# Perceiver layer: masked cross-attention, clamped self-attention and expert-choice feed-forward

A Trainium2 kernel in Tile, and a series of changes to it. Each change is traced through the code, then its result is given.

The kernel runs one layer over four batches of 128 tokens with the residual stream held in `xs`. Cross-attention projects keys and values per 512-column block of `ctx_t`, adds the mask and side bias through `keyb`, takes a row maximum and `Exp` per head, transposes the probabilities on TensorE and accumulates the value product in `acc`. Self-attention repeats the pattern with clamped scores and no mask or row maximum, and the feed-forward part ranks tokens per expert, gathers 32 per batch by matmul, runs eight experts and scatters the results back by matmul. Until the experts run, TensorE writes PSUM through the tags `mm`, `tr` and `acc` (eight banks in all), VectorE and ScalarE drain it, and weights stream in by DMA into the slots of `wpool` and `fw`. The semaphores between engines and the reuse of slots are generated from each tile's reads and writes.

## The inputs

The reference program's inputs, by name, type and shape:

~~~text
x: float32 [4, 128, 512]
ctx_1024: float32 [4, 2048, 512]
fside_BxS2_0: float32 [4, 2048]
mask_BxS2_bk0: bool [4, 2048]
L0_xattn_Wq_w: float32 [512, 512]
L0_xattn_Wq_b: float32 [512]
L0_xattn_Wkv_w: float32 [1024, 512]
L0_xattn_Wkv_b: float32 [1024]
L0_xattn_out_w: float32 [512, 512]
L0_xattn_out_b: float32 [512]
L0_attn_Wq: float32 [512, 512]
L0_attn_bq: float32 [512]
L0_attn_Wk: float32 [512, 512]
L0_attn_bk: float32 [512]
L0_attn_Wv: float32 [512, 512]
L0_attn_bv: float32 [512]
L0_attn_Wo: float32 [512, 512]
L0_attn_bo: float32 [512]
L0_ffn_gate_w: float32 [512, 8]
L0_ffn_w1: float32 [8, 512, 2048]
L0_ffn_w2: float32 [8, 2048, 512]
~~~

## The kernel

This version passes the check below.

~~~python
from contextlib import ExitStack
import concourse.bass as bass
import concourse.tile as tile
from concourse import mybir
from concourse._compat import with_exitstack
from concourse.masks import make_identity
F32 = mybir.dt.float32
BF16 = mybir.dt.bfloat16
I32 = mybir.dt.int32
U8 = mybir.dt.uint8
AF = mybir.ActivationFunctionType
ALU = mybir.AluOpType
AX = mybir.AxisListType
PSUM = bass.MemoryType.PSUM
P = 128
B, S, D = 4, 128, 512
SK = 2048
H, DH = 16, 32
NE, FF = 8, 2048
CAP = 32
C = D // P
KB = SK // 512
LN_EPS = 1e-5
LO, HI = 1e-7, 1.0 - 1e-7
SCALE = DH**-0.5
MASKED = -3.0e38
FLOOR = -1.0e38
@with_exitstack
def perceiver_layer(
    ctx: ExitStack,
    tc: tile.TileContext,
    x,
    ctx_t,
    side,
    mask,
    xq_w,
    xk_w,
    xv_w,
    xo_w,
    xq_b,
    xk_b,
    xv_b,
    xo_b,
    aq_w,
    ak_w,
    av_w,
    ao_w,
    aq_b,
    ak_b,
    av_b,
    ao_b,
    gate_w,
    w1,
    w2,
    out,
):
    nc = tc.nc
    const = ctx.enter_context(tc.tile_pool(name="const", bufs=1))
    small = ctx.enter_context(tc.tile_pool(name="small", bufs=3))
    dram = ctx.enter_context(tc.tile_pool(name="dram", bufs=1, space=bass.MemoryType.DRAM))
    ident = const.tile([P, P], F32, name="ident")
    make_identity(nc, ident)
    ones = const.tile([P, P], F32, name="ones")
    nc.gpsimd.memset(ones, 1.0)
    earlier = const.tile([P, P], F32, name="earlier")
    nc.gpsimd.affine_select(
        out=earlier,
        in_=ones,
        compare_op=ALU.is_ge,
        fill=0.0,
        base=-1,
        pattern=[[-1, P]],
        channel_multiplier=1,
    )
    slot_i = const.tile([P, CAP], I32, name="slot_i")
    nc.gpsimd.iota(slot_i, pattern=[[1, CAP]], base=0, channel_multiplier=0)
    slot = const.tile([P, CAP], F32, name="slot")
    nc.vector.tensor_copy(slot, slot_i)
    eps = const.tile([P, 1], F32, name="eps")
    nc.gpsimd.memset(eps, LN_EPS)
    xs = const.tile([P, B, D], F32, name="xs")
    nc.sync.dma_start(out=xs, in_=x.rearrange("b t d -> t b d"))
    def columns(src, name):
        t = const.tile([P, C], F32, name=name)
        nc.scalar.dma_start(out=t, in_=src)
        return t
    def rows(src, name, pool=const):
        t = pool.tile([P, D], F32, name=name)
        nc.scalar.dma_start(out=t, in_=src.partition_broadcast(P))
        return t
    keyb_dram = dram.tile([B, SK], F32, name="keyb_dram")
    side_sb = const.tile([P, B * SK // P], F32, name="side_sb")
    mask_sb = const.tile([P, B * SK // P], U8, name="mask_sb")
    nc.scalar.dma_start(out=side_sb, in_=side.rearrange("b (p f) -> (b p) f", f=B * SK // P))
    nc.scalar.dma_start(out=mask_sb, in_=mask.rearrange("b (p f) -> (b p) f", f=B * SK // P))
    zeros = const.tile([P, B * SK // P], F32, name="zeros")
    nc.vector.memset(zeros, 0.0)
    pad = const.tile([P, B * SK // P], F32, name="pad")
    nc.vector.memset(pad, MASKED)
    nc.vector.copy_predicated(pad, mask_sb, zeros)
    nc.vector.tensor_add(side_sb, side_sb, pad)
    nc.scalar.dma_start(
        out=keyb_dram.rearrange("b (p f) -> (b p) f", f=B * SK // P), in_=side_sb
    )
    xq_bc = columns(xq_b, "xq_bc")
    xk_bc = columns(xk_b, "xk_bc")
    xk_bs = const.tile([P, C], F32, name="xk_bs")
    nc.vector.tensor_scalar_mul(xk_bs, xk_bc, SCALE)
    xv_br = rows(xv_b, "xv_br")
    xo_br = rows(xo_b, "xo_br")
    wpool = ctx.enter_context(tc.tile_pool(name="wpool", bufs=4))
    def weight(src, name):
        t = wpool.tile([P, C, D], F32, tag="w", name=name)
        nc.sync.dma_start(out=t, in_=src.rearrange("(c p) o -> p c o", p=P))
        return t
    def layer_norm(dst, src, name):
        stats = small.tile([P, nc.vector.BN_STATS_DIM], F32, tag="stats", name=f"st_{name}")
        nc.vector.bn_stats(stats, src)
        mv = small.tile([P, nc.vector.BN_AGGR_DIM], F32, tag="mv", name=f"mv_{name}")
        nc.vector.bn_aggr(mv, stats)
        rstd = small.tile([P, 1], F32, tag="rstd", name=f"rs_{name}")
        nc.scalar.activation(rstd, mv[:, 1:2], AF.Sqrt, bias=eps)
        nc.vector.reciprocal(rstd, rstd)
        nc.vector.tensor_scalar(
            dst, src, mv[:, 0:1], rstd, op0=ALU.subtract, op1=ALU.mult
        )
    def transpose_rows(dst, src, psum, name):
        pt = psum.tile([P, C, P], F32, tag="tr", name=f"tp_{name}", bufs=2)
        for c in range(C):
            nc.tensor.transpose(pt[:, c, :], src[:, c * P : (c + 1) * P], ident)
        nc.vector.tensor_copy(dst, pt)
    def project(psum, lhs, rhs, name):
        ps = psum.tile([P, D], F32, tag="mm", name=f"ps_{name}", bufs=4)
        for c in range(C):
            nc.tensor.matmul(ps, lhsT=lhs(c), rhs=rhs(c), start=(c == 0), stop=(c == C - 1))
        return ps
    attn_psum = tc.tile_pool(name="attn_psum", bufs=1, space=PSUM)
    psum = attn_psum.__enter__()
    with (
        tc.tile_pool(name="kv", bufs=4) as kv,
        tc.tile_pool(name="xa", bufs=2) as xa,
        tc.tile_pool(name="xa1", bufs=1) as xa1,
    ):
        w_q = weight(xq_w, "w_q")
        w_k = weight(xk_w, "w_k")
        w_v = weight(xv_w, "w_v")
        w_o = weight(xo_w, "w_o")
        xnt = xa.tile([P, C, B * S], F32, tag="in", name="xnt")
        for b in range(B):
            xn = small.tile([P, D], F32, tag="xn", name=f"xn_{b}", bufs=2)
            layer_norm(xn, xs[:, b, :], f"x{b}")
            transpose_rows(xnt[:, :, b * S : (b + 1) * S], xn, psum, f"x{b}")
        qt = xa1.tile([P, C, B * S], F32, name="qt")
        for c in range(C):
            ps = project(
                psum, lambda i: w_q[:, i, c * P : (c + 1) * P], lambda i: xnt[:, i, :], f"q{c}"
            )
            nc.scalar.activation(qt[:, c, :], ps, AF.Identity, bias=xq_bc[:, c : c + 1])
        for b in range(B):
            keyb = xa1.tile([P, SK], F32, tag="keyb", name=f"keyb_{b}")
            nc.scalar.dma_start(out=keyb, in_=keyb_dram[b].partition_broadcast(P))
            kt, vs = [], []
            for kb in range(KB):
                cx = xa.tile([P, C, 512], F32, tag="in", name=f"cx_{b}_{kb}")
                nc.sync.dma_start(
                    out=cx,
                    in_=ctx_t[b, :, kb * 512 : (kb + 1) * 512].rearrange("(c p) s -> p c s", p=P),
                )
                k_t = kv.tile([P, C, 512], F32, tag="kt", name=f"kt_{b}_{kb}")
                v_t = kv.tile([P, 4, D], F32, tag="vt", name=f"vt_{b}_{kb}")
                for c in range(C):
                    ps = project(
                        psum,
                        lambda i: w_k[:, i, c * P : (c + 1) * P],
                        lambda i: cx[:, i, :],
                        f"k{b}_{kb}_{c}",
                    )
                    nc.scalar.activation(
                        k_t[:, c, :], ps, AF.Identity, bias=xk_bs[:, c : c + 1], scale=SCALE
                    )
                for j in range(4):
                    ps = project(
                        psum,
                        lambda i: cx[:, i, j * P : (j + 1) * P],
                        lambda i: w_v[:, i, :],
                        f"v{b}_{kb}_{j}",
                    )
                    nc.vector.tensor_add(v_t[:, j, :], ps, xv_br)
                kt.append(k_t)
                vs.append(v_t)
            acc = psum.tile([P, H, DH], F32, tag="acc", name=f"acc_{b}", bufs=2)
            total = small.tile([P, H], F32, tag="total", name=f"total_{b}", bufs=2)
            for c in range(C):
                sc = [
                    xa.tile([P, SK], F32, tag="sc", name=f"sc_{b}_{c}_{r}", bufs=4)
                    for r in range(4)
                ]
                top = small.tile([P, 4, KB], F32, tag="top", name=f"top_{b}_{c}")
                for kb in range(KB):
                    for r in range(4):
                        rr = slice(r * DH, (r + 1) * DH)
                        ps = psum.tile([P, 512], F32, tag="mm", name=f"s_{b}_{c}_{kb}_{r}", bufs=4)
                        nc.tensor.matmul(
                            ps,
                            lhsT=qt[rr, c, b * S : (b + 1) * S],
                            rhs=kt[kb][rr, c, :],
                            start=True,
                            stop=True,
                        )
                        cols = slice(kb * 512, (kb + 1) * 512)
                        nc.vector.tensor_tensor_reduce(
                            out=sc[r][:, cols],
                            in0=ps,
                            in1=keyb[:, cols],
                            scale=1.0,
                            scalar=FLOOR,
                            op0=ALU.add,
                            op1=ALU.max,
                            accum_out=top[:, r, kb : kb + 1],
                        )
                ntop = small.tile([P, 4], F32, tag="ntop", name=f"ntop_{b}_{c}")
                nc.vector.tensor_reduce(ntop, top, AX.X, ALU.max, negate=True)
                for r in range(4):
                    h = 4 * c + r
                    nc.scalar.activation(
                        sc[r],
                        sc[r],
                        AF.Exp,
                        bias=ntop[:, r : r + 1],
                        accum_out=total[:, h : h + 1],
                    )
                    prob_t = xa.tile([P, SK // P, P], F32, tag="pt", name=f"pt_{b}_{h}")
                    for g in range(KB):
                        tp = psum.tile([P, 4, P], F32, tag="tr", name=f"tp_{b}_{h}_{g}", bufs=2)
                        for i in range(4):
                            k0 = (4 * g + i) * P
                            nc.tensor.transpose(tp[:, i, :], sc[r][:, k0 : k0 + P], ident)
                        if g % 2 == 0:
                            nc.vector.tensor_copy(prob_t[:, 4 * g : 4 * g + 4, :], tp)
                        else:
                            nc.scalar.copy(prob_t[:, 4 * g : 4 * g + 4, :], tp)
                    for kc in range(SK // P):
                        nc.tensor.matmul(
                            acc[:, h, :],
                            lhsT=prob_t[:, kc, :],
                            rhs=vs[kc // 4][:, kc % 4, h * DH : (h + 1) * DH],
                            start=(kc == 0),
                            stop=(kc == SK // P - 1),
                        )
            inv = small.tile([P, H], F32, tag="inv", name=f"inv_{b}", bufs=2)
            nc.vector.reciprocal(inv, total)
            att = small.tile([P, H, DH], F32, tag="xn", name=f"att_{b}", bufs=2)
            nc.vector.tensor_mul(att, acc, inv.unsqueeze(2).to_broadcast([P, H, DH]))
            att_t = small.tile([P, C, P], F32, tag="xn_t", name=f"att_t_{b}", bufs=2)
            transpose_rows(att_t, att.rearrange("p h d -> p (h d)"), psum, f"att{b}")
            ps = project(psum, lambda i: att_t[:, i, :], lambda i: w_o[:, i, :], f"o{b}")
            res = small.tile([P, D], F32, tag="res", name=f"res_{b}", bufs=2)
            nc.vector.tensor_add(res, ps, xo_br)
            nc.vector.tensor_add(xs[:, b, :], xs[:, b, :], res)
    fw = ctx.enter_context(tc.tile_pool(name="fw", bufs=10))
    def expert_weights(e):
        first, second = [], []
        for f in range(4):
            t = fw.tile([P, C, 512], F32, tag="fw", name=f"w1_{e}_{f}")
            nc.sync.dma_start(
                out=t,
                in_=w1[e, :, f * 512 : (f + 1) * 512].rearrange("(c p) f -> p c f", p=P),
            )
            first.append(t)
        for f in range(4):
            t = fw.tile([P, 4, D], F32, tag="fw", name=f"w2_{e}_{f}")
            nc.sync.dma_start(
                out=t,
                in_=w2[e, f * 512 : (f + 1) * 512, :].rearrange("(c p) d -> p c d", p=P),
            )
            second.append(t)
        return first, second
    with tc.tile_pool(name="sa", bufs=1) as sa:
        w_q = weight(aq_w, "a_wq")
        w_k = weight(ak_w, "a_wk")
        w_v = weight(av_w, "a_wv")
        w_o = weight(ao_w, "a_wo")
        aq_bc = columns(aq_b, "aq_bc")
        ak_bc = columns(ak_b, "ak_bc")
        av_br = rows(av_b, "av_br", sa)
        ao_br = rows(ao_b, "ao_br", sa)
        ahead = expert_weights(0)
        def clamp_nan(dst, y, name, scale=None):
            num = sa.tile([P, D], F32, tag="num", name=f"num_{name}", bufs=2)
            nc.vector.tensor_tensor(num, y, y, ALU.is_equal)
            low = sa.tile([P, D], F32, tag="low", name=f"low_{name}", bufs=2)
            if scale is None:
                nc.vector.tensor_scalar_max(low, y, LO)
            else:
                nc.vector.tensor_scalar(low, y, scale, LO, op0=ALU.mult, op1=ALU.max)
            nc.vector.scalar_tensor_tensor(dst, low, HI, num, op0=ALU.min, op1=ALU.mult)
        xnt = sa.tile([P, C, B * S], F32, name="a_xnt")
        for b in range(B):
            xn = small.tile([P, D], F32, tag="xn", name=f"a_xn_{b}", bufs=2)
            layer_norm(xn, xs[:, b, :], f"a{b}")
            transpose_rows(xnt[:, :, b * S : (b + 1) * S], xn, psum, f"a{b}")
        qt = sa.tile([P, C, B * S], F32, name="a_qt")
        kt = sa.tile([P, C, B * S], F32, name="a_kt")
        for dst, w, bias, scale, what in (
            (qt, w_q, aq_bc, SCALE, "q"),
            (kt, w_k, ak_bc, None, "k"),
        ):
            for c in range(C):
                ps = project(
                    psum,
                    lambda i: w[:, i, c * P : (c + 1) * P],
                    lambda i: xnt[:, i, :],
                    f"a{what}{c}",
                )
                y = sa.tile([P, D], F32, tag="y", name=f"y_{what}{c}", bufs=2)
                nc.scalar.activation(y, ps, AF.Identity, bias=bias[:, c : c + 1])
                clamp_nan(dst[:, c, :], y, f"{what}{c}", scale)
        vs = sa.tile([P, B, D], F32, name="a_v")
        for b in range(B):
            ps = project(
                psum, lambda i: xnt[:, i, b * S : (b + 1) * S], lambda i: w_v[:, i, :], f"av{b}"
            )
            y = sa.tile([P, D], F32, tag="y", name=f"y_v{b}", bufs=2)
            nc.vector.tensor_add(y, ps, av_br)
            clamp_nan(vs[:, b, :], y, f"v{b}")
        for b in range(B):
            bs = slice(b * S, (b + 1) * S)
            banks = [
                psum.tile([P, C, S], F32, tag="mm", name=f"a_s_{b}_{r}", bufs=4) for r in range(4)
            ]
            for c in range(C):
                for r in range(4):
                    rr = slice(r * DH, (r + 1) * DH)
                    nc.tensor.matmul(
                        banks[r][:, c, :],
                        lhsT=qt[rr, c, bs],
                        rhs=kt[rr, c, bs],
                        start=True,
                        stop=True,
                    )
            pr = sa.tile([P, 4, C, S], F32, tag="pr", name=f"pr_{b}")
            for r in range(4):
                nc.vector.tensor_scalar(
                    pr[:, r, :, :], banks[r], LO, HI, op0=ALU.max, op1=ALU.min
                )
            nc.scalar.activation(pr, pr, AF.Exp)
            total = small.tile([P, 4, C], F32, tag="total", name=f"a_total_{b}", bufs=2)
            nc.vector.tensor_reduce(total, pr, AX.X, ALU.add)
            inv = small.tile([P, 4, C], F32, tag="inv", name=f"a_inv_{b}", bufs=2)
            nc.vector.reciprocal(inv, total)
            nc.vector.tensor_mul(pr, pr, inv.unsqueeze(3).to_broadcast([P, 4, C, S]))
            prob_t = sa.tile([P, 4, C, S], F32, tag="prt", name=f"prt_{b}")
            for r in range(4):
                tp = psum.tile([P, C, S], F32, tag="tr", name=f"a_tp_{b}_{r}", bufs=2)
                for c in range(C):
                    nc.tensor.transpose(tp[:, c, :], pr[:, r, c, :], ident)
                nc.vector.tensor_scalar(
                    prob_t[:, r, :, :], tp, LO, HI, op0=ALU.max, op1=ALU.min
                )
            acc = psum.tile([P, H, DH], F32, tag="acc", name=f"a_acc_{b}", bufs=2)
            for h in range(H):
                nc.tensor.matmul(
                    acc[:, h, :],
                    lhsT=prob_t[:, h % 4, h // 4, :],
                    rhs=vs[:, b, h * DH : (h + 1) * DH],
                    start=True,
                    stop=True,
                )
            att = small.tile([P, D], F32, tag="xn", name=f"a_att_{b}", bufs=2)
            nc.vector.tensor_scalar(
                att, acc.rearrange("p h d -> p (h d)"), LO, HI, op0=ALU.max, op1=ALU.min
            )
            att_t = small.tile([P, C, P], F32, tag="xn_t", name=f"a_att_t_{b}", bufs=2)
            transpose_rows(att_t, att, psum, f"a_att{b}")
            ps = project(psum, lambda i: att_t[:, i, :], lambda i: w_o[:, i, :], f"ao{b}")
            y = sa.tile([P, D], F32, tag="y", name=f"y_o{b}", bufs=2)
            nc.vector.tensor_add(y, ps, ao_br)
            res = small.tile([P, D], F32, tag="res", name=f"a_res_{b}", bufs=2)
            clamp_nan(res, y, f"o{b}")
            nc.vector.tensor_add(xs[:, b, :], xs[:, b, :], res)
    fa = ctx.enter_context(tc.tile_pool(name="fa", bufs=1))
    gw = fa.tile([P, C, NE], F32, name="gw")
    nc.scalar.dma_start(out=gw, in_=gate_w)
    xin_t = fa.tile([P, C, NE, B, CAP], F32, name="xin_t")
    back = fa.tile([P, NE, B, CAP], F32, name="back")
    back_t = fa.tile([P, NE, S], F32, name="back_t")
    for b in range(B):
        xn = small.tile([P, D], F32, tag="xn", name=f"f_xn_{b}", bufs=2)
        layer_norm(xn, xs[:, b, :], f"f{b}")
        xn_t = small.tile([P, C, P], F32, tag="xn_t", name=f"f_xn_t_{b}", bufs=2)
        transpose_rows(xn_t, xn, psum, f"f{b}")
        ps = psum.tile([P, NE], F32, tag="mm", name=f"gate_{b}", bufs=4)
        for c in range(C):
            nc.tensor.matmul(
                ps, lhsT=xn_t[:, c, :], rhs=gw[:, c, :], start=(c == 0), stop=(c == C - 1)
            )
        ntop = small.tile([P, 1], F32, tag="g_ntop", name=f"g_ntop_{b}")
        nc.vector.tensor_reduce(ntop, ps, AX.X, ALU.max, negate=True)
        prob = small.tile([P, NE], F32, tag="g_prob", name=f"g_prob_{b}")
        total = small.tile([P, 1], F32, tag="g_total", name=f"g_total_{b}")
        nc.scalar.activation(prob, ps, AF.Exp, bias=ntop, accum_out=total)
        nc.vector.reciprocal(total, total)
        nc.vector.tensor_scalar_mul(prob, prob, total)
        diag = fa.tile([P, NE, S], F32, tag="diag", name=f"diag_{b}")
        nc.vector.tensor_mul(
            diag,
            prob.unsqueeze(2).to_broadcast([P, NE, S]),
            ident.unsqueeze(1).to_broadcast([P, NE, S]),
        )
        rank = small.tile([P, NE], F32, tag="rank", name=f"rank_{b}")
        for half in range(2):
            he = slice(4 * half, 4 * half + 4)
            every = psum.tile([P, 4, S], F32, tag="mm", name=f"every_{b}_{half}", bufs=4)
            nc.tensor.matmul(every, lhsT=ones, rhs=diag[:, he, :], start=True, stop=True)
            tmp = fa.tile([P, 4, S], F32, tag="tmp", name=f"tmp_{b}_{half}", bufs=2)
            nc.vector.tensor_mul(tmp, every, ident.unsqueeze(1).to_broadcast([P, 4, S]))
            own = small.tile([P, 4], F32, tag="own", name=f"own_{b}_{half}")
            nc.vector.tensor_reduce(own, tmp, AX.X, ALU.add)
            own_b = own.unsqueeze(2).to_broadcast([P, 4, S])
            ahead_of = fa.tile([P, 4, S], F32, tag="ahead_of", name=f"ahead_{b}_{half}", bufs=2)
            nc.vector.tensor_tensor(tmp, every, own_b, ALU.is_equal)
            nc.vector.tensor_tensor(ahead_of, every, own_b, ALU.is_gt)
            nc.gpsimd.tensor_mul(tmp, tmp, earlier.unsqueeze(1).to_broadcast([P, 4, S]))
            nc.gpsimd.tensor_add(ahead_of, ahead_of, tmp)
            nc.vector.tensor_reduce(rank[:, he], ahead_of, AX.X, ALU.add)
        pick = fa.tile([P, NE, CAP], F32, tag="pick", name=f"pick_{b}", bufs=2)
        nc.vector.tensor_tensor(
            pick,
            rank.unsqueeze(2).to_broadcast([P, NE, CAP]),
            slot.unsqueeze(1).to_broadcast([P, NE, CAP]),
            ALU.is_equal,
        )
        nc.vector.tensor_mul(
            back[:, :, b, :], pick, prob.unsqueeze(2).to_broadcast([P, NE, CAP])
        )
        for half in range(2):
            ps = psum.tile([P, 2, NE, CAP], F32, tag="mm", name=f"xin_{b}_{half}", bufs=4)
            for i in range(2):
                c = 2 * half + i
                nc.tensor.matmul(
                    ps[:, i, :, :],
                    lhsT=xn[:, c * P : (c + 1) * P],
                    rhs=pick,
                    start=True,
                    stop=True,
                )
            for i in range(2):
                c = 2 * half + i
                if i == 0:
                    nc.vector.tensor_copy(xin_t[:, c, :, b, :], ps[:, i, :, :])
                else:
                    nc.scalar.copy(xin_t[:, c, :, b, :], ps[:, i, :, :])
    for half in range(2):
        tp = psum.tile([P, 4, S], F32, tag="tr", name=f"back_tp_{half}", bufs=2)
        for i in range(4):
            nc.tensor.transpose(
                tp[:, i, :], back[:, 4 * half + i, :, :].rearrange("p b s -> p (b s)"), ident
            )
        nc.vector.tensor_copy(back_t[:, 4 * half : 4 * half + 4, :], tp)
    attn_psum.__exit__(None, None, None)
    pf = ctx.enter_context(tc.tile_pool(name="pf", bufs=2, space=PSUM))
    outs = [pf.tile([P, D], F32, tag=f"out{b}", name=f"out_{b}", bufs=1) for b in range(B)]
    for e in range(NE):
        first, second = ahead
        if e + 1 < NE:
            ahead = expert_weights(e + 1)
        hid = fa.tile([P, FF // P, P], F32, tag="hid", name=f"hid_{e}", bufs=2)
        for f in range(4):
            ph = pf.tile([P, 4, P], F32, tag="ph", name=f"ph_{e}_{f}")
            for i in range(4):
                for c in range(C):
                    nc.tensor.matmul(
                        ph[:, i, :],
                        lhsT=first[f][:, c, i * P : (i + 1) * P],
                        rhs=xin_t[:, c, e, :, :],
                        start=(c == 0),
                        stop=(c == C - 1),
                    )
            nc.scalar.activation(hid[:, 4 * f : 4 * f + 4, :], ph, AF.Gelu_apprx_tanh)
        py = pf.tile([P, D], F32, tag="py", name=f"py_{e}")
        for f in range(FF // P):
            nc.tensor.matmul(
                py,
                lhsT=hid[:, f, :],
                rhs=second[f // 4][:, f % 4, :],
                start=(f == 0),
                stop=(f == FF // P - 1),
            )
        ys = fa.tile([P, D], F32, tag="ys", name=f"ys_{e}", bufs=2)
        nc.vector.tensor_copy(ys, py)
        for b in range(B):
            bs = slice(b * CAP, (b + 1) * CAP)
            nc.tensor.matmul(
                outs[b], lhsT=back_t[bs, e, :], rhs=ys[bs, :], start=(e == 0), stop=(e == NE - 1)
            )
    for b in range(B):
        half_o = fa.tile([P, D], BF16, tag="half_o", name=f"half_o_{b}", bufs=2)
        nc.vector.tensor_copy(half_o, outs[b])
        fin = fa.tile([P, D], F32, tag="fin", name=f"fin_{b}", bufs=2)
        nc.vector.tensor_add(fin, xs[:, b, :], half_o)
        nc.sync.dma_start(out=out[b], in_=fin)
def kernel(**inputs):
    import numpy as np
    import concourse.bacc as bacc
    from concourse.bass_utils import run_bass_kernel_spmd
    a = {k: np.asarray(v) for k, v in inputs.items()}
    def cols(v):
        return v.reshape(C, P).T
    wkv, bkv = a["L0_xattn_Wkv_w"], a["L0_xattn_Wkv_b"]
    laid = {
        "x": a["x"],
        "ctx_t": a["ctx_1024"].transpose(0, 2, 1),
        "side": a["fside_BxS2_0"],
        "mask": a["mask_BxS2_bk0"],
        "xq_w": a["L0_xattn_Wq_w"].T,
        "xk_w": wkv[:D].T,
        "xv_w": wkv[D:].T,
        "xo_w": a["L0_xattn_out_w"].T,
        "xq_b": cols(a["L0_xattn_Wq_b"]),
        "xk_b": cols(bkv[:D]),
        "xv_b": bkv[D:],
        "xo_b": a["L0_xattn_out_b"],
        "aq_w": a["L0_attn_Wq"].T,
        "ak_w": a["L0_attn_Wk"].T,
        "av_w": a["L0_attn_Wv"].T,
        "ao_w": a["L0_attn_Wo"].T,
        "aq_b": cols(a["L0_attn_bq"]),
        "ak_b": cols(a["L0_attn_bk"]),
        "av_b": a["L0_attn_bv"],
        "ao_b": a["L0_attn_bo"],
        "gate_w": a["L0_ffn_gate_w"].reshape(C, P, NE).transpose(1, 0, 2),
        "w1": a["L0_ffn_w1"],
        "w2": a["L0_ffn_w2"],
    }
    nc = bacc.Bacc("TRN2", target_bir_lowering=False, num_devices=1)
    arrays, args = {}, []
    for name, v in laid.items():
        v = np.ascontiguousarray(v)
        arrays[f"in_{name}"] = v
        args.append(
            nc.dram_tensor(f"in_{name}", v.shape, mybir.dt.from_np(v.dtype), kind="ExternalInput").ap()
        )
    args.append(nc.dram_tensor("out_0", (B, S, D), F32, kind="ExternalOutput").ap())
    with tile.TileContext(nc) as tc:
        perceiver_layer(tc, *args)
    r = run_bass_kernel_spmd(nc, [arrays], core_ids=[0])
    return r.results[0]["out_0"]
~~~

## The check

Each version is built for the chip and then run in the instruction-level simulator with its race detector on. The run must end, and the outputs must be finite and agree with the reference within bounds. A version can fail by a data race (a PSUM bank conflict among them), a semaphore race, a deadlock, NaN or inf, wrong values, a read of memory that it has not written, or a refusal by the build. The simulator fills memory that was never written with NaN and refuses most reads of bytes that still belong to an earlier tile. Tile gives a tile its slot at its first write; tiles of one tag take their slots in the order in which the code first writes them, while other ready work may be reordered; a deadlock over slots is found when the kernel is built.

## Change 1, to the kernel above

~~~diff
--- before.py
+++ after.py
@@ -188,9 +188,10 @@
                     nc.vector.tensor_add(v_t[:, j, :], ps, xv_br)
                 kt.append(k_t)
                 vs.append(v_t)
-            acc = psum.tile([P, H, DH], F32, tag="acc", name=f"acc_{b}", bufs=2)
-            total = small.tile([P, H], F32, tag="total", name=f"total_{b}", bufs=2)
+            att_t = small.tile([P, C, S], F32, tag="xn_t", name=f"att_t_{b}", bufs=2)
             for c in range(C):
+                acc = psum.tile([P, S], F32, tag="acc", name=f"acc_{b}_{c}", bufs=2)
+                total = small.tile([P, 4], F32, tag="total", name=f"total_{b}_{c}")
                 sc = [
                     xa.tile([P, SK], F32, tag="sc", name=f"sc_{b}_{c}_{r}", bufs=4)
                     for r in range(4)
@@ -227,7 +228,7 @@
                         sc[r],
                         AF.Exp,
                         bias=ntop[:, r : r + 1],
-                        accum_out=total[:, h : h + 1],
+                        accum_out=total[:, r : r + 1],
                     )
                     prob_t = xa.tile([P, SK // P, P], F32, tag="pt", name=f"pt_{b}_{h}")
                     for g in range(KB):
@@ -241,18 +242,20 @@
                             nc.scalar.copy(prob_t[:, 4 * g : 4 * g + 4, :], tp)
                     for kc in range(SK // P):
                         nc.tensor.matmul(
-                            acc[:, h, :],
-                            lhsT=prob_t[:, kc, :],
-                            rhs=vs[kc // 4][:, kc % 4, h * DH : (h + 1) * DH],
+                            acc[r * DH : (r + 1) * DH, :],
+                            lhsT=vs[kc // 4][:, kc % 4, h * DH : (h + 1) * DH],
+                            rhs=prob_t[:, kc, :],
                             start=(kc == 0),
                             stop=(kc == SK // P - 1),
                         )
-            inv = small.tile([P, H], F32, tag="inv", name=f"inv_{b}", bufs=2)
-            nc.vector.reciprocal(inv, total)
-            att = small.tile([P, H, DH], F32, tag="xn", name=f"att_{b}", bufs=2)
-            nc.vector.tensor_mul(att, acc, inv.unsqueeze(2).to_broadcast([P, H, DH]))
-            att_t = small.tile([P, C, P], F32, tag="xn_t", name=f"att_t_{b}", bufs=2)
-            transpose_rows(att_t, att.rearrange("p h d -> p (h d)"), psum, f"att{b}")
+                nc.vector.reciprocal(total, total)
+                inv = small.tile([P, 4, DH], F32, tag="inv", name=f"inv_{b}_{c}")
+                nc.vector.tensor_copy(inv, total.unsqueeze(2).to_broadcast([P, 4, DH]))
+                ps = psum.tile([P, S], F32, tag="mm", name=f"inv_t_{b}_{c}", bufs=4)
+                nc.tensor.matmul(ps, lhsT=inv, rhs=ident, start=True, stop=True)
+                inv_t = small.tile([P, S], F32, tag="inv_t", name=f"inv_t_{b}_{c}")
+                nc.vector.tensor_copy(inv_t, ps)
+                nc.vector.tensor_mul(att_t[:, c, :], acc, inv_t)
             ps = project(psum, lambda i: att_t[:, i, :], lambda i: w_o[:, i, :], f"o{b}")
             res = small.tile([P, D], F32, tag="res", name=f"res_{b}", bufs=2)
             nc.vector.tensor_add(res, ps, xo_br)
@@ -344,9 +347,9 @@
                     pr[:, r, :, :], banks[r], LO, HI, op0=ALU.max, op1=ALU.min
                 )
             nc.scalar.activation(pr, pr, AF.Exp)
-            total = small.tile([P, 4, C], F32, tag="total", name=f"a_total_{b}", bufs=2)
+            total = small.tile([P, 4, C], F32, tag="a_total", name=f"a_total_{b}", bufs=2)
             nc.vector.tensor_reduce(total, pr, AX.X, ALU.add)
-            inv = small.tile([P, 4, C], F32, tag="inv", name=f"a_inv_{b}", bufs=2)
+            inv = small.tile([P, 4, C], F32, tag="a_inv", name=f"a_inv_{b}", bufs=2)
             nc.vector.reciprocal(inv, total)
             nc.vector.tensor_mul(pr, pr, inv.unsqueeze(3).to_broadcast([P, 4, C, S]))
             prob_t = sa.tile([P, 4, C, S], F32, tag="prt", name=f"prt_{b}")
~~~

Cross-attention now accumulates each group of four heads already transposed, in a per-`c` `acc` of `[P, S]`, and normalises it with reciprocals transposed by a matmul against `ident`, while the self-attention sums get their own tags. Two things are to be checked: whether each head's `start=True` group leaves the other heads' partitions of `acc` intact, and whether `inv_t` carries each head's reciprocal on the rows where `acc` holds that head.

`acc` is `[P, S]`, 512 bytes per partition in one bank, and head `r` writes `acc[r * DH : (r + 1) * DH, :]`, which is partitions 32r to 32r + 31 and one whole quadrant. Its sixteen matmuls start only at `kc == 0`. The Trainium skill, page "PSUM — Partial Sum Buffer", states that a starting matmul clears written bits over its bank in the quadrants it writes, and clears no data. Four heads occupy four quadrants, so no start reaches another head's bits or sums.

`Exp` puts the sum of head 4c + r in `total[:, r]`, and all four columns are written before the reciprocal. `inv[q, r, d]` repeats that value over 32 values of d. With `lhsT=inv` and `rhs=ident`, output row 32r + d, column q, equals `inv[q, r, d]`. Row 32r + d of `acc` holds feature d of the same head for query q, so the rows agree.

`total` and `inv` now take the pool's three slots at every call, and `a_total` and `a_inv` take two, so each tag has a single count.

Verdict: it passes the check.

Result: the version passed the check.

## Change 2, on top of change 1

~~~diff
--- before.py
+++ after.py
@@ -79,7 +79,7 @@
     eps = const.tile([P, 1], F32, name="eps")
     nc.gpsimd.memset(eps, LN_EPS)
     xs = const.tile([P, B, D], F32, name="xs")
-    nc.sync.dma_start(out=xs, in_=x.rearrange("b t d -> t b d"))
+    nc.scalar.dma_start(out=xs, in_=x.rearrange("b t d -> t b d"))
     def columns(src, name):
         t = const.tile([P, C], F32, name=name)
         nc.scalar.dma_start(out=t, in_=src)
@@ -141,24 +141,12 @@
         tc.tile_pool(name="xa", bufs=2) as xa,
         tc.tile_pool(name="xa1", bufs=1) as xa1,
     ):
-        w_q = weight(xq_w, "w_q")
         w_k = weight(xk_w, "w_k")
         w_v = weight(xv_w, "w_v")
-        w_o = weight(xo_w, "w_o")
-        xnt = xa.tile([P, C, B * S], F32, tag="in", name="xnt")
-        for b in range(B):
-            xn = small.tile([P, D], F32, tag="xn", name=f"xn_{b}", bufs=2)
-            layer_norm(xn, xs[:, b, :], f"x{b}")
-            transpose_rows(xnt[:, :, b * S : (b + 1) * S], xn, psum, f"x{b}")
-        qt = xa1.tile([P, C, B * S], F32, name="qt")
-        for c in range(C):
-            ps = project(
-                psum, lambda i: w_q[:, i, c * P : (c + 1) * P], lambda i: xnt[:, i, :], f"q{c}"
-            )
-            nc.scalar.activation(qt[:, c, :], ps, AF.Identity, bias=xq_bc[:, c : c + 1])
+        w_q = w_o = qt = None
         for b in range(B):
             keyb = xa1.tile([P, SK], F32, tag="keyb", name=f"keyb_{b}")
-            nc.scalar.dma_start(out=keyb, in_=keyb_dram[b].partition_broadcast(P))
+            nc.gpsimd.dma_start(out=keyb, in_=keyb_dram[b].partition_broadcast(P))
             kt, vs = [], []
             for kb in range(KB):
                 cx = xa.tile([P, C, 512], F32, tag="in", name=f"cx_{b}_{kb}")
@@ -188,6 +176,20 @@
                     nc.vector.tensor_add(v_t[:, j, :], ps, xv_br)
                 kt.append(k_t)
                 vs.append(v_t)
+            if b == 0:
+                w_q = weight(xq_w, "w_q")
+                w_o = weight(xo_w, "w_o")
+                xnt = xa.tile([P, C, B * S], F32, tag="in", name="xnt")
+                for i in range(B):
+                    xn = small.tile([P, D], F32, tag="xn", name=f"xn_{i}", bufs=2)
+                    layer_norm(xn, xs[:, i, :], f"x{i}")
+                    transpose_rows(xnt[:, :, i * S : (i + 1) * S], xn, psum, f"x{i}")
+                qt = xa1.tile([P, C, B * S], F32, name="qt")
+                for c in range(C):
+                    ps = project(
+                        psum, lambda i: w_q[:, i, c * P : (c + 1) * P], lambda i: xnt[:, i, :], f"q{c}"
+                    )
+                    nc.scalar.activation(qt[:, c, :], ps, AF.Identity, bias=xq_bc[:, c : c + 1])
             att_t = small.tile([P, C, S], F32, tag="xn_t", name=f"att_t_{b}", bufs=2)
             for c in range(C):
                 acc = psum.tile([P, S], F32, tag="acc", name=f"acc_{b}_{c}", bufs=2)
@@ -260,7 +262,7 @@
             res = small.tile([P, D], F32, tag="res", name=f"res_{b}", bufs=2)
             nc.vector.tensor_add(res, ps, xo_br)
             nc.vector.tensor_add(xs[:, b, :], xs[:, b, :], res)
-    fw = ctx.enter_context(tc.tile_pool(name="fw", bufs=10))
+    fw = ctx.enter_context(tc.tile_pool(name="fw", bufs=8))
     def expert_weights(e):
         first, second = [], []
         for f in range(4):
@@ -341,7 +343,7 @@
                         start=True,
                         stop=True,
                     )
-            pr = sa.tile([P, 4, C, S], F32, tag="pr", name=f"pr_{b}")
+            pr = sa.tile([P, 4, C, S], F32, tag="pr", name=f"pr_{b}", bufs=2)
             for r in range(4):
                 nc.vector.tensor_scalar(
                     pr[:, r, :, :], banks[r], LO, HI, op0=ALU.max, op1=ALU.min
@@ -351,8 +353,8 @@
             nc.vector.tensor_reduce(total, pr, AX.X, ALU.add)
             inv = small.tile([P, 4, C], F32, tag="a_inv", name=f"a_inv_{b}", bufs=2)
             nc.vector.reciprocal(inv, total)
-            nc.vector.tensor_mul(pr, pr, inv.unsqueeze(3).to_broadcast([P, 4, C, S]))
-            prob_t = sa.tile([P, 4, C, S], F32, tag="prt", name=f"prt_{b}")
+            nc.gpsimd.tensor_mul(pr, pr, inv.unsqueeze(3).to_broadcast([P, 4, C, S]))
+            prob_t = sa.tile([P, 4, C, S], F32, tag="prt", name=f"prt_{b}", bufs=2)
             for r in range(4):
                 tp = psum.tile([P, C, S], F32, tag="tr", name=f"a_tp_{b}_{r}", bufs=2)
                 for c in range(C):
~~~

The change moves the query projection behind the first batch's keys and values, moves some DMAs and a multiply to other engines, and resizes `fw`, `pr` and `prt`. Two things are to be checked: whether `expert_weights(e + 1)` can get its eight `fw` slots while expert `e` still has to be read, and whether `xnt` can take an `in` slot between batch 0's and batch 1's `cx` tiles.

Each expert fills eight `fw` slots: four tiles in `first`, four in `second`. A `w1` slot is released when the `ph` matmuls of its `f` have read it, and a `w2` slot when its four `py` matmuls have. Those matmuls need expert `e`'s own loads, `xin_t`, `hid` and PSUM slots, and none needs a tile of `e + 1`. The next expert's loads wait on them, and no circle closes. In bytes, `fw` (64 KiB) and `sa` (80 KiB) take the 144 KiB that `kv`, `xa` and `xa1` held before.

Tag `in` has two slots, first written in the order `cx_0_0` to `cx_0_3`, `xnt`, `cx_1_0`. `xnt` waits for the projections of `cx_0_2`, which need `w_k`, `w_v` and a `kt` and a `vt` slot, of which batch 0 finds four each free, but no query. `xnt` is then released by the four query projections, whose `w_q` is loaded ahead of every batch 1 block. All four `layer_norm` calls read `xs` before batch 0's residual add changes it, so the queries come from the original rows.

Verdict: it passes the check.

Result: the version passed the check.

## Change 3, to the kernel above

~~~diff
--- before.py
+++ after.py
@@ -96,7 +96,7 @@
     zeros = const.tile([P, B * SK // P], F32, name="zeros")
     nc.vector.memset(zeros, 0.0)
     pad = const.tile([P, B * SK // P], F32, name="pad")
-    nc.vector.memset(pad, MASKED)
+    nc.vector.memset(pad, float("-inf"))
     nc.vector.copy_predicated(pad, mask_sb, zeros)
     nc.vector.tensor_add(side_sb, side_sb, pad)
     nc.scalar.dma_start(
@@ -511,7 +511,7 @@
         "x": a["x"],
         "ctx_t": a["ctx_1024"].transpose(0, 2, 1),
         "side": a["fside_BxS2_0"],
-        "mask": a["mask_BxS2_bk0"],
+        "mask": a["mask_BxS2_bk0"].view(np.uint8),
         "xq_w": a["L0_xattn_Wq_w"].T,
         "xk_w": wkv[:D].T,
         "xv_w": wkv[D:].T,
~~~

Masked positions of `pad` are now filled with negative infinity in place of `MASKED`, and the host passes the mask viewed as `uint8`. Two things are to be checked: whether `ntop` stays finite so that `Exp` meets no difference of infinities in `sc`, and whether the viewed mask keeps the shape and byte values that `mask_sb` and `copy_predicated` expect.

`tensor_tensor_reduce` adds `keyb` to `ps`, so masked columns of `sc` would be negative infinity, but its maximum is seeded with `scalar=FLOOR`, -1.0e38. Every entry of `top` is at least that, so `ntop` is finite. `Exp` then adds a finite bias to negative infinity, and the Trainium skill, page "ScalarE: Activation LUTs", gives 0 for `Exp` of negative infinity. No difference of infinities arises.

`mask_sb` is `U8` and is filled by a DMA on the scalar queue, which cannot cast, so the host array has one byte per element. `.view(np.uint8)` keeps its shape of 4 by 2048 and every byte, and `copy_predicated` sees the same predicate.

The deciding place is `pad` itself. The memset fills all 128 × 64 elements with negative infinity, and `nc.vector.copy_predicated(pad, mask_sb, zeros)` replaces only those with a nonzero mask byte. Every masked position still holds an infinity when `nc.vector.tensor_add(side_sb, side_sb, pad)` consumes it, and the check fails a version on inf. Only that rule is broken: on a chip these positions would end as zero weights.

Verdict: it produces NaN or inf.

Result: the version produced NaN or inf.

~~~text
NonfiniteError: pad_87 has 6928 nonfinite elements, 84.5703125%
~~~

## Change 4, on top of change 1

~~~diff
--- before.py
+++ after.py
@@ -360,21 +360,19 @@
                 nc.vector.tensor_scalar(
                     prob_t[:, r, :, :], tp, LO, HI, op0=ALU.max, op1=ALU.min
                 )
-            acc = psum.tile([P, H, DH], F32, tag="acc", name=f"a_acc_{b}", bufs=2)
-            for h in range(H):
-                nc.tensor.matmul(
-                    acc[:, h, :],
-                    lhsT=prob_t[:, h % 4, h // 4, :],
-                    rhs=vs[:, b, h * DH : (h + 1) * DH],
-                    start=True,
-                    stop=True,
-                )
-            att = small.tile([P, D], F32, tag="xn", name=f"a_att_{b}", bufs=2)
-            nc.vector.tensor_scalar(
-                att, acc.rearrange("p h d -> p (h d)"), LO, HI, op0=ALU.max, op1=ALU.min
-            )
-            att_t = small.tile([P, C, P], F32, tag="xn_t", name=f"a_att_t_{b}", bufs=2)
-            transpose_rows(att_t, att, psum, f"a_att{b}")
+            acc = psum.tile([P, C, S], F32, tag="acc", name=f"a_acc_{b}", bufs=2)
+            for c in range(C):
+                for r in range(4):
+                    h = 4 * c + r
+                    nc.tensor.matmul(
+                        acc[r * DH : (r + 1) * DH, c, :],
+                        lhsT=vs[:, b, h * DH : (h + 1) * DH],
+                        rhs=prob_t[:, r, c, :],
+                        start=True,
+                        stop=True,
+                    )
+            att_t = small.tile([P, C, S], F32, tag="xn_t", name=f"a_att_t_{b}", bufs=2)
+            nc.vector.tensor_scalar(att_t, acc, LO, HI, op0=ALU.max, op1=ALU.min)
             ps = project(psum, lambda i: att_t[:, i, :], lambda i: w_o[:, i, :], f"ao{b}")
             y = sa.tile([P, D], F32, tag="y", name=f"y_o{b}", bufs=2)
             nc.vector.tensor_add(y, ps, ao_br)
~~~

Self-attention now computes its output already transposed in `acc` of `[P, C, S]`, clamps it straight into `att_t`, and drops `att` and its `transpose_rows` call. Two things are to be checked: whether each `start=True` matmul leaves the results already in that bank of `acc` readable, and whether row `r * DH + d` of block `c` matches the feature order that `w_o` contracts.

`acc` of `[P, C, S]` in F32 takes 4 × 128 × 4 = 2048 bytes per partition, one bank. Each of sixteen matmuls writes the 32 partitions of quadrant `r` and the 128 columns of block `c`, so no two share an element. `start=True` clears the written bits of quadrant `r` across the bank, including blocks already finished there, but it leaves their bytes, which VectorE can still read. Every matmul also has `stop=True`, so nothing accumulates later onto a cleared bit. The clamp into `att_t` depends on all sixteen writes.

`prob_t[:, r, c, :]` has keys on partitions and queries on columns, and `lhsT` holds the 32 value columns of head h = 4c + r. Output row 32r + d of block `c` is thus feature 32h + d = 128c + 32r + d. `weight` loads `w_o` with `"(c p) o -> p c o"`, so its row p of block `c` is feature 128c + p, and p = 32r + d agrees.

Cross-attention's smaller `acc` tiles ask for the same `bufs=2`, and a slot is one bank for either shape.

Verdict: it passes the check.

Result: the version passed the check.

## Change 5, to the kernel above

~~~diff
--- before.py
+++ after.py
@@ -357,21 +357,19 @@
                 nc.vector.tensor_scalar(
                     prob_t[:, r, :, :], tp, LO, HI, op0=ALU.max, op1=ALU.min
                 )
-            acc = psum.tile([P, H, DH], F32, tag="acc", name=f"a_acc_{b}", bufs=2)
-            for h in range(H):
-                nc.tensor.matmul(
-                    acc[:, h, :],
-                    lhsT=prob_t[:, h % 4, h // 4, :],
-                    rhs=vs[:, b, h * DH : (h + 1) * DH],
-                    start=True,
-                    stop=True,
-                )
-            att = small.tile([P, D], F32, tag="xn", name=f"a_att_{b}", bufs=2)
-            nc.vector.tensor_scalar(
-                att, acc.rearrange("p h d -> p (h d)"), LO, HI, op0=ALU.max, op1=ALU.min
-            )
-            att_t = small.tile([P, C, P], F32, tag="xn_t", name=f"a_att_t_{b}", bufs=2)
-            transpose_rows(att_t, att, psum, f"a_att{b}")
+            acc = psum.tile([P, C, S], F32, tag="acc", name=f"a_acc_{b}", bufs=2)
+            for c in range(C):
+                for r in range(4):
+                    h = 4 * c + r
+                    nc.tensor.matmul(
+                        acc[r * DH : (r + 1) * DH, c, :],
+                        lhsT=vs[:, b, h * DH : (h + 1) * DH],
+                        rhs=prob_t[:, r, c, :],
+                        start=True,
+                        stop=True,
+                    )
+            att_t = small.tile([P, C, S], F32, tag="xn_t", name=f"a_att_t_{b}", bufs=2)
+            nc.vector.tensor_scalar(att_t, acc, LO, HI, op0=ALU.max, op1=ALU.min)
             ps = project(psum, lambda i: att_t[:, i, :], lambda i: w_o[:, i, :], f"ao{b}")
             y = sa.tile([P, D], F32, tag="y", name=f"y_o{b}", bufs=2)
             nc.vector.tensor_add(y, ps, ao_br)
~~~

In self-attention the value matmul swaps its operands so that `acc` comes out transposed, and one clamp writes `att_t` without the earlier `att` tile and transposes. Two things are to be checked: whether `att_t` orders its features as `transpose_rows` did for `w_o`, and whether sixteen `start=True` matmuls into one bank of `acc` keep one another's finished data.

`transpose_rows` turned columns c × 128 to c × 128 + 127 of `att` into block `c`, so row p was feature 128c + p, and `att` kept head h at columns 32h to 32h + 31. Now head h = 4c + r is written to `acc[r * DH : (r + 1) * DH, c, :]`, so row 32r + d of block `c` is feature 128c + 32r + d, which is 32h + d. The matmul still contracts the 128 keys that lie on the partitions of both `vs` and `prob_t`, and gives 32 features by 128 queries. The clamp is elementwise, so each value meets the same limits, and `project` reads the same layout.

The bank of `acc` holds 4 blocks × 128 columns × 4 bytes = 2048 bytes. Within quadrant `r`, the four matmuls for c = 0 to 3 use disjoint columns. A start for c = 1 clears the bits of quadrant `r`, block 0 included, but not its data, and other quadrants keep theirs. Every sum is complete in one matmul with `stop=True`, so no later addition consults a cleared bit. VectorE reads all sixteen finished pieces after their writes.

Verdict: it passes the check.

Result: the version passed the check.

## Change 6, on top of change 4

~~~diff
--- before.py
+++ after.py
@@ -347,9 +347,9 @@
                     pr[:, r, :, :], banks[r], LO, HI, op0=ALU.max, op1=ALU.min
                 )
             nc.scalar.activation(pr, pr, AF.Exp)
-            total = small.tile([P, 4, C], F32, tag="a_total", name=f"a_total_{b}", bufs=2)
+            total = small.tile([P, 4, C], F32, tag="total", name=f"a_total_{b}", bufs=2)
             nc.vector.tensor_reduce(total, pr, AX.X, ALU.add)
-            inv = small.tile([P, 4, C], F32, tag="a_inv", name=f"a_inv_{b}", bufs=2)
+            inv = small.tile([P, 4, C], F32, tag="inv", name=f"a_inv_{b}", bufs=2)
             nc.vector.reciprocal(inv, total)
             nc.vector.tensor_mul(pr, pr, inv.unsqueeze(3).to_broadcast([P, 4, C, S]))
             prob_t = sa.tile([P, 4, C, S], F32, tag="prt", name=f"prt_{b}")
~~~

The self-attention sums and reciprocals return from tags `a_total` and `a_inv` to `total` and `inv`, which the cross-attention tiles of the `small` pool also use. Two things are to be checked: whether tiles of one tag may ask for `bufs=2` here and the pool's default of three there, and whether the shared slots fit both shapes and are released before their next first write.

`small` is opened with `bufs=3`. In the version it starts from, cross-attention calls `small.tile([P, 4], F32, tag="total", name=f"total_{b}_{c}")` with no `bufs`, so tag `total` has three slots. Self-attention now calls `small.tile([P, 4, C], F32, tag="total", name=f"a_total_{b}", bufs=2)` in the same pool. All tiles of one tag share one set of slots, and that set cannot have both three and two. The conflict is between two allocation arguments, so it stands as soon as the kernel is built, at the first self-attention `total`.

The shapes would fit: a slot is sized to the largest tile of its tag, 64 bytes for `total` and 512 for `inv`. Release would hold too, since the last cross-attention reader of `total` is the copy into `inv`, and that of `inv` is the matmul against `ident`, both earlier in the code.

Tag `inv` carries a second fault of the same kind, three slots against `bufs=2`. The code asks for `total` before `inv`, so `total` is met first. The build stops before anything runs on a chip.

Verdict: the build refuses it.

Result: the version was refused by the build.

~~~text
AssertionError: In a pool, same tags must have the same bufs, align_bytes and offset, but bufs 2 != 3 or align_bytes 32 != 32 or offset None != None for total
  line 546, in kernel: perceiver_layer(tc, *args)
  line 350, in perceiver_layer: total = small.tile([P, 4, C], F32, tag="total", name=f"a_total_{b}", bufs=2)
~~~

## Change 7, to the kernel above

~~~diff
--- before.py
+++ after.py
@@ -23,8 +23,7 @@
 LN_EPS = 1e-5
 LO, HI = 1e-7, 1.0 - 1e-7
 SCALE = DH**-0.5
-MASKED = -3.0e38
-FLOOR = -1.0e38
+LOWEST = -3.0e38
 @with_exitstack
 def perceiver_layer(
     ctx: ExitStack,
@@ -84,8 +83,8 @@
         t = const.tile([P, C], F32, name=name)
         nc.scalar.dma_start(out=t, in_=src)
         return t
-    def rows(src, name, pool=const):
-        t = pool.tile([P, D], F32, name=name)
+    def rows(src, name):
+        t = const.tile([P, D], F32, name=name)
         nc.scalar.dma_start(out=t, in_=src.partition_broadcast(P))
         return t
     keyb_dram = dram.tile([B, SK], F32, name="keyb_dram")
@@ -96,7 +95,7 @@
     zeros = const.tile([P, B * SK // P], F32, name="zeros")
     nc.vector.memset(zeros, 0.0)
     pad = const.tile([P, B * SK // P], F32, name="pad")
-    nc.vector.memset(pad, MASKED)
+    nc.vector.memset(pad, float("-inf"))
     nc.vector.copy_predicated(pad, mask_sb, zeros)
     nc.vector.tensor_add(side_sb, side_sb, pad)
     nc.scalar.dma_start(
@@ -192,7 +191,7 @@
             total = small.tile([P, H], F32, tag="total", name=f"total_{b}", bufs=2)
             for c in range(C):
                 sc = [
-                    xa.tile([P, SK], F32, tag="sc", name=f"sc_{b}_{c}_{r}", bufs=4)
+                    xa.tile([P, SK], F32, tag="sc", name=f"sc_{b}_{c}_{r}", bufs=5)
                     for r in range(4)
                 ]
                 top = small.tile([P, 4, KB], F32, tag="top", name=f"top_{b}_{c}")
@@ -213,7 +212,7 @@
                             in0=ps,
                             in1=keyb[:, cols],
                             scale=1.0,
-                            scalar=FLOOR,
+                            scalar=LOWEST,
                             op0=ALU.add,
                             op1=ALU.max,
                             accum_out=top[:, r, kb : kb + 1],
@@ -282,8 +281,8 @@
         w_o = weight(ao_w, "a_wo")
         aq_bc = columns(aq_b, "aq_bc")
         ak_bc = columns(ak_b, "ak_bc")
-        av_br = rows(av_b, "av_br", sa)
-        ao_br = rows(ao_b, "ao_br", sa)
+        av_br = rows(av_b, "av_br")
+        ao_br = rows(ao_b, "ao_br")
         ahead = expert_weights(0)
         def clamp_nan(dst, y, name, scale=None):
             num = sa.tile([P, D], F32, tag="num", name=f"num_{name}", bufs=2)
@@ -511,7 +510,7 @@
         "x": a["x"],
         "ctx_t": a["ctx_1024"].transpose(0, 2, 1),
         "side": a["fside_BxS2_0"],
-        "mask": a["mask_BxS2_bk0"],
+        "mask": a["mask_BxS2_bk0"].view(np.uint8),
         "xq_w": a["L0_xattn_Wq_w"].T,
         "xk_w": wkv[:D].T,
         "xv_w": wkv[D:].T,
~~~

The mask fill becomes negative infinity, `LOWEST` replaces `FLOOR` as the maximum's seed, `sc` gets five slots, `av_br` and `ao_br` move to `const`, and the mask is viewed as `uint8`. Two things are to be checked: whether `const` and the fifth `sc` slot fit SBUF beside the other pools open in cross-attention, and whether `ntop` stays finite with the new fill and seed.

`const` lives for the whole kernel, so `av_br` and `ao_br`, 2048 bytes each, count during cross-attention too. With slots padded to 32 bytes, `const` is 15104 + 4096 = 19200 bytes per partition. `small` takes at least 13600, `wpool` 4 × 8192 = 32768 and `kv` 8 × 8192 = 65536. `xa` holds two `in`, five `sc` and two `pt` slots, 9 × 8192 = 73728. The sum is 204832. The Trainium skill, page "SBUF — State Buffer", leaves 224 − 16 = 208 KiB, or 212992 bytes, so at most 8160 remain. `xa1` needs 16384 for `qt` and `keyb`, and cannot be placed.

With `scalar=LOWEST`, every entry of `top` is at least -3.0e38, which fp32 holds, so `ntop` stays finite and `Exp` of negative infinity plus a finite bias is 0. The fill still leaves negative infinity in `pad` wherever the mask byte is zero, and `tensor_add` then reads it, which the check counts as inf. That second fault needs a run, while the pools are placed during the build, so `xa1` is met first.

Verdict: the build refuses it.

Result: the version was refused by the build.

~~~text
ValueError: Not enough space for pool "xa1" with 16 kb per partition, max_allocated=0 in MemoryType.SB. There was 7.8125 kb per partition left
  Pool allocated at kernel.py:141
  line 544, in kernel: perceiver_layer(tc, *args)
~~~

## Change 8, to the kernel above

~~~diff
--- before.py
+++ after.py
@@ -282,8 +282,8 @@
         w_o = weight(ao_w, "a_wo")
         aq_bc = columns(aq_b, "aq_bc")
         ak_bc = columns(ak_b, "ak_bc")
-        av_br = rows(av_b, "av_br", sa)
-        ao_br = rows(ao_b, "ao_br", sa)
+        av_br = rows(av_b, "av_br")
+        ao_br = rows(ao_b, "ao_br")
         ahead = expert_weights(0)
         def clamp_nan(dst, y, name, scale=None):
             num = sa.tile([P, D], F32, tag="num", name=f"num_{name}", bufs=2)
@@ -511,7 +511,7 @@
         "x": a["x"],
         "ctx_t": a["ctx_1024"].transpose(0, 2, 1),
         "side": a["fside_BxS2_0"],
-        "mask": a["mask_BxS2_bk0"],
+        "mask": a["mask_BxS2_bk0"].view(np.uint8),
         "xq_w": a["L0_xattn_Wq_w"].T,
         "xk_w": wkv[:D].T,
         "xv_w": wkv[D:].T,
~~~

The self-attention bias rows `av_br` and `ao_br` are now allocated in `const` in place of `sa`, and the host passes the mask viewed as `uint8`. Two things are to be checked: whether the larger `const` fits SBUF beside `wpool`, `small`, `kv`, `xa` and `xa1`, and whether the viewed mask has the shape and values that the load into `mask_sb` needs.

`const` stays open for the whole kernel, so the two rows of 512 floats, 2 × 2048 bytes, are reserved during cross-attention as well, long before `sa` opens. With each slot padded to 32 bytes, the pool held 15104 bytes per partition: `xs` 8192, `xv_br` and `xo_br` 4096, and the smaller tiles 2816. It now holds 19200.

Beside it stand `small` with at least 13600, `wpool` with 4 × 8192 = 32768, and `kv` and `xa` with 8 × 8192 = 65536 each. Together they take 196640. Usable SBUF is at most 224 KiB less 16 KiB of descriptor scratch, 212992 bytes, so at most 16352 remain. `xa1` holds one `qt` and one `keyb` of 8192 each, 16384 bytes, and falls short by at least 32. The pool cannot be placed.

The mask place holds. `mask_sb` is `U8` and its load goes through the scalar queue, which cannot cast, so the array has one byte per element. `.view(np.uint8)` keeps the 4 by 2048 shape and the bytes. The build stops at `xa1` regardless.

Verdict: the build refuses it.

Result: the version was refused by the build.

~~~text
ValueError: Not enough space for pool "xa1" with 16 kb per partition, max_allocated=0 in MemoryType.SB. There was 15.8125 kb per partition left
  Pool allocated at kernel.py:142
  line 545, in kernel: perceiver_layer(tc, *args)
~~~
